# A change to a kernel

A Trainium2 kernel in raw Bass. Each change is traced through the code before it is run; then its result is given, and at the end why.

## The inputs

From the reference program:

~~~python
kernel_name = 'mk_lm_tower_d1_tok_ids1024_r4_f59bf0'
~~~

The reference program's inputs, by name, type and shape:

~~~text
x: int32 [16, 128]
L0_tok_base_weight: float32 [256, 8000]
L0_tok_lora_A: float32 [8000, 16]
L0_tok_lora_B: float32 [16, 256]
L0_attn_Wq: float32 [256, 256]
L0_attn_Wk: float32 [256, 256]
L0_attn_Wv: float32 [256, 512]
L0_attn_Wg: float32 [256, 512]
L0_attn_gk_w1: float32 [256, 16]
L0_attn_gk_w2: float32 [16, 256]
L0_attn_gk_b2: float32 [256]
L0_attn_g_norm_w: float32 [128]
L0_attn_Wo: float32 [512, 256]
L0_ffn_w1: float32 [8, 256, 704]
L0_ffn_w3: float32 [8, 256, 704]
L0_ffn_w2: float32 [8, 704, 256]
~~~

## The kernel

This version passes the check below. Parts that the changes do not touch are left out, as marked.

~~~python
import concourse.bass as bass
from concourse import mybir
from contextlib import ExitStack
B, S, D = 16, 128, 256
VOCAB, RANK = 8000, 16
H, DV, CHUNK = 4, 128, 64
DK = D // H
NV = H * DV
GATE_NORM, EPS = 16.0, 1e-5
E, F = 8, 704
P = 128
KT = D // P
TW = D + RANK
NP = B // 2
PT = 2 * S
FC = -(-F // P)
FT = F - (FC - 1) * P
POS = S // E
ET = B * POS
# ... lines 20 to 26 left out
BLK = 32
LK = 2 * BLK + RANK + 1
TABLE_LN_EXP, TABLE_SILU = 6, 18
def need(eng, sem, count):
    if isinstance(count, int) and count <= 0:
        return
    eng.wait_ge(sem, count)
def wait_apart(eng, sem, count, passed):
    need(eng, sem, count)
    eng.sem_inc(passed, 1)
def least(count, top):
    return min(count, top) if isinstance(count, int) else count
def layer_kernel(nc, ids, table, w_attn, w_o, low_rank, g_norm, w13, w2_main, w2_tail,
# ... lines 40 to 43 left out
    with ctx:
        def sb(name, shape, dt=f32):
            return ctx.enter_context(nc.sbuf_tensor(name, shape, dt))
        def sem(name):
            return ctx.enter_context(nc.semaphore(name))
        ident = sb("ident", [P, P])
        mask = sb("mask", [P, P])
        cum_w = sb("cum_w", [P, P])
        minus_half = sb("minus_half", [P, 8])
        lr_w = sb("lr_w", [3 * BLK, 2, D], f32r)
# ... lines 54 to 56 left out
        wo_hi = sb("wo_hi", [P, H, D], f32r)
        wo_lo = sb("wo_lo", [P, H, D], f32r)
# ... lines 59 to 65 left out
        G = sb("G", [P, 2, TW])
        Hres = sb("Hres", [P, B, D])
        stats = sb("stats", [P, 2, 6])
        mv = sb("mv", [P, 2, 2])
        veps = sb("veps", [P, 2])
        rstd = sb("rstd", [P, 2])
        stats2 = sb("stats2", [P, 2, 6])
        mv2 = sb("mv2", [P, 2, 2])
        veps2 = sb("veps2", [P, 2])
        rstd2 = sb("rstd2", [P, 2])
        xn = sb("xn", [P, 2, D])
        x_hi = sb("x_hi", [P, KT, PT], f32r)
        x_lo = sb("x_lo", [P, KT, PT], f32r)
        lr_x = sb("lr_x", [3 * BLK, 2, PT], f32r)
# ... lines 80 to 85 left out
        qg = sb("qg", [P, KT, PT])
        kg = sb("kg", [P, KT, PT])
        am = sb("am", [P, 2, 2, 2, P])
        sq = sb("sq", [P, NV])
        ss = sb("ss", [P, 2, H])
        ms = sb("ms", [P, 2, H])
        rr = sb("rr", [P, 2, H])
        og = sb("og", [P, 2, NV])
        o_hi = sb("o_hi", [P, 2, H, P], f32r)
        o_lo = sb("o_lo", [P, 2, H, P], f32r)
        xn2 = sb("xn2", [P, 2, D])
        x2_hi = sb("x2_hi", [P, E * KT * ET], f32r)
        x2_lo = sb("x2_lo", [P, E * KT * ET], f32r)
        s_act = am[:, :, :, :, :].rearrange("p a b c t -> p (a b c t)")
        h32 = og[:, :, :].rearrange("p a n -> p (a n)")
        h_hi = o_hi[:, :, :, :].rearrange("p a h t -> p (a h t)")
# ... lines 102 to 107 stand in the diff
        o_ps = [bank[3], bank[2]]
# ... lines 109 to 115 stand in the diff
        y_ps = [bank[3], bank[4]]
        ids_in, ids_done, consts, lr_in, wa_in, wa_rest_in, wo_in, gn_in = map(
            sem, ["ids_in", "ids_done", "consts", "lr_in", "wa_in", "wa_rest_in", "wo_in", "gn_in"])
        ids_sel = sem("ids_sel")
        gathered = [sem(f"gathered{t}") for t in range(2)]
        wa_hi_done, wa_lo_done, ones_done = sem("wa_hi_done"), sem("wa_lo_done"), sem("ones_done")
# ... lines 122 to 128 stand in the diff
        z_done = sem("z_done")
        abs_done, exp_done, ln_done, gk_done = sem("abs_done"), sem("exp_done"), sem("ln_done"), sem("gk_done")
        cum_done, epos_done, eneg_done = sem("cum_done"), sem("epos_done"), sem("eneg_done")
        q_done, k_done, qg_done, kg_done = sem("q_done"), sem("k_done"), sem("qg_done"), sem("kg_done")
        v_done, v_copied, g_done, silu_done = sem("v_done"), sem("v_copied"), sem("g_done"), sem("silu_done")
        a_done, am_done, pv_done = sem("a_done"), sem("am_done"), sem("pv_done")
        sq_done, ss_done, ms_done, rr_done = sem("sq_done"), sem("ss_done"), sem("ms_done"), sem("rr_done")
        og_done, ot_done, ohi_done, olo_done = sem("og_done"), sem("ot_done"), sem("ohi_done"), sem("olo_done")
        wo_done, h2_done, h2_stored = sem("wo_done"), sem("h2_done"), sem("h2_stored")
        bn2_done, mv2_done, veps2_done, rstd2_done, xn2_done = (
            sem("bn2_done"), sem("mv2_done"), sem("veps2_done"), sem("rstd2_done"), sem("xn2_done"))
        xt2_done, x2hi_done, x2lo_done = sem("xt2_done"), sem("x2hi_done"), sem("x2lo_done")
        raw13a_in, raw13b_in, raw2_in = (
            [sem(f"{part}_in{s}") for s in range(2)] for part in ("raw13a", "raw13b", "raw2"))
        w13_hi_done, w13_lo_done = sem("w13_hi_done"), sem("w13_lo_done")
        w2_hi_done, w2_lo_done = sem("w2_hi_done"), sem("w2_lo_done")
        up_done, act_done, mul_done, hhi_done, hlo_done, down_done = (
            sem("up_done"), sem("act_done"), sem("mul_done"), sem("hhi_done"), sem("hlo_done"), sem("down_done"))
# ... lines 147 to 167 stand in the diff
        def experts(eng, expert):
            expert(0, 0)
            expert(1, 1)
            with eng.Fori(1, E // 2) as pair:
                for s in range(2):
                    expert(pair * 2 + s, s)
        def chunk13(c):
            return (c * C13, C13 if c < FC - 1 else T13)
        def chunk2(c):
            return (W13 + c * D, D)
        def rows2(c):
            return P if c < FC - 1 else FT
        def first_chunk(i):
            return not isinstance(i, int) or 0 <= i - 2 < FC
        def first13(c):
            a, n = chunk13(c) if isinstance(c, int) else (c * C13, C13)
            return slice(a, a + n) if isinstance(c, int) else bass.ds(a, n)
        def first2(c):
            rows = slice(0, rows2(c) if isinstance(c, int) else P)
            return rows, slice(W13 + c * D, W13 + (c + 1) * D) if isinstance(c, int) else bass.ds(c * D + W13, D)
        def raw_count(e, s):
            return (e // 2 + 1) * 16 if isinstance(e, int) else (e - s) * 8 + 16
# ... lines 190 to 197 stand in the diff
            sp.dma_start(lr_raw, low_rank.rearrange("p (a n) -> p a n", a=2)).then_inc(lr_in, 16)
            wa_raw = raw[1][:, 0:KT * WCOLS].rearrange("p (k n) -> p k n", k=KT)
            wa_dram = w_attn.rearrange("(k p) n -> p k n", p=P)
            sp.dma_start(wa_raw[:, :, 0:WQK], wa_dram[:, :, 0:WQK]).then_inc(wa_in, 16)
            sp.dma_start(gn_sb[:, :], g_norm).then_inc(gn_in, 16)
            for t in range(2):
                sp.wait_ge(gathered[t], 16)
            sp.dma_start(wa_raw[:, :, WQK:WCOLS], wa_dram[:, :, WQK:WCOLS]).then_inc(wa_rest_in, 16)
            for t in range(2):
                sp.wait_ge(gathered[t], 32)
            sp.dma_start(raw[1][:, KT * WCOLS:KT * WCOLS + H * D].rearrange("p (h n) -> p h n", h=H),
                         w_o.rearrange("(h p) n -> p h n", p=P)).then_inc(wo_in, 16)
            def of_expert(w, e, cols=slice(None)):
                if isinstance(e, int):
                    return w[e, :, cols]
                return w[bass.ds(e, 1), :, cols].rearrange("e p n -> p (e n)")
            def load_expert(e, s, refill=False):
                if refill:
                    sp.wait_ge(w13_lo_done, (e - 2) * FC + FC // 2)
                sp.dma_start(raw[s][:, 0:HALF13], of_expert(w13, e, slice(0, HALF13))).then_inc(raw13a_in[s], 16)
                if refill:
                    sp.wait_ge(w13_lo_done, (e - 1) * FC)
                sp.dma_start(raw[s][:, HALF13:W13], of_expert(w13, e, slice(HALF13, W13))).then_inc(raw13b_in[s], 16)
                if refill:
                    sp.wait_ge(w2_lo_done, (e - 1) * FC)
                sp.dma_start(raw[s][:, W13:W13 + (FC - 1) * D], of_expert(w2_main, e)).then_inc(raw2_in[s], 16)
                sp.dma_start(raw[s][0:FT, W13 + (FC - 1) * D:RAW], of_expert(w2_tail, e)).then_inc(raw2_in[s], 16)
            load_expert(0, 0)
            sp.wait_ge(wa_lo_done, 3)
# ... lines 227 to 242 left out
            sp.wait_ge(x2lo_done, NP)
# ... lines 244 to 256 left out
            for s in range(2):
                sp.wait_ge(stored[s], 16 * (E // 2))
        @block.gpsimd
        def _(pool):
# ... lines 261 to 264 left out
            select(5, ident[:, :], ALU.not_equal, 1.0, 0, -1, 1)
            select(6, mask[:, :], ALU.is_ge, 0.0, 0, 1, -1)
            select(7, cum_w[0:CHUNK, :], ALU.is_ge, -1.0 / GATE_NORM, 0, 1, -1)
            select(8, cum_w[CHUNK:P, :], ALU.is_ge, 0.0, -CHUNK, 1, -1)
            pool.wait_ge(consts, 9)
            pool.wait_ge(ids_done, 3)
            def gather(j):
                if on(j):
                    for t in range(2):
# ... lines 274 to 280 stand in the diff
                            G[:, t, :], None, table,
                            bass.IndirectOffsetOnAxis(ap=ids_now[:, t:t + 1], axis=0)).then_inc(gathered[t], 16)
            def split_first(c):
                cols = first13(c)
                pool.wait_ge(w13_hi_done, c + 1)
                nc.gpsimd.tensor_tensor(e_lo[:, cols], raw[0][:, cols],
                                        e_hi[:, cols].bitcast(f32), ALU.subtract).then_inc(w13_lo_done, 1)
            def step(i):
                def second_rstd():
                    j = i - 2
                    need(pool, rstd2_done, j)
                    wait_apart(pool, mv2_done, j + 1, pool_passed)
                    nc.gpsimd.tensor_scalar(veps2[:, :], mv2[:, :, 1], 1.0, EPS, ALU.mult, ALU.add).then_inc(veps2_done, 1)
                    pool.wait_ge(veps2_done, j + 1)
                    need(pool, xn2_done, j)
                    nc.gpsimd.tensor_tensor(rstd2[:, :], veps2[:, :], minus_half[:, 0:2], ALU.pow).then_inc(rstd2_done, 1)
                if on(i - 2) and not late(i - 1):
                    second_rstd()
                if on(i + 1):
                    j = i + 1
                    need(pool, rstd_done, j)
                    wait_apart(pool, mv_done, j + 1, pool_passed)
                    nc.gpsimd.tensor_scalar(veps[:, :], mv[:, :, 1], 1.0, EPS, ALU.mult, ALU.add).then_inc(veps_done, 1)
                    pool.wait_ge(veps_done, j + 1)
                    need(pool, xn_done, j)
                    nc.gpsimd.tensor_tensor(rstd[:, :], veps[:, :], minus_half[:, 0:2], ALU.pow).then_inc(rstd_done, 1)
                    if not on(i - 1):
                        gather(j + 1)
                if on(i - 1):
                    j = i - 1
                    for t in range(2):
                        need(pool, rr_done, 2 * j + t - 1)
                        wait_apart(pool, ss_done, 2 * j + t + 1, pool_passed)
                        nc.gpsimd.tensor_scalar(ms[:, t, :], ss[:, t, :], 1.0 / DV, EPS, ALU.mult, ALU.add).then_inc(ms_done, 1)
                        pool.wait_ge(ms_done, 2 * j + t + 1)
                        need(pool, og_done, 2 * j + t - 1)
                        nc.gpsimd.tensor_tensor(rr[:, t, :], ms[:, t, :], minus_half[:, 0:H], ALU.pow).then_inc(rr_done, 1)
                    if late(j):
                        second_rstd()
                    if on(i + 1):
                        gather(i + 2)
# ... lines 322 to 333 stand in the diff
                    pool.wait_ge(w13_hi_done, (e + 1) * FC + c + 1)
                    nc.gpsimd.tensor_tensor(e_lo[:, a:a + n], raw[1 - s][:, a:a + n],
                                            e_hi[:, a:a + n].bitcast(f32), ALU.subtract).then_inc(w13_lo_done, 1)
            with pool.Fori(0, E // 2 - 1) as pair:
                for s in range(2):
                    expert(pair * 2 + s, s)
            expert(E - 2, 0)
        @block.scalar
        def _(act):
            def copy(dst, src):
                return nc.scalar.activation(dst, src, ACT.Copy)
            def table_set(n):
                act.add_instruction(mybir.InstLoadActFuncSet(
                    name=nc.get_next_instruction_name(), engine=mybir.EngineType.Activation, act_func_set_id=n))
            wa_raw = raw[1][:, 0:KT * WCOLS].rearrange("p (k n) -> p k n", k=KT)
            act.wait_ge(ones_done, 1)
            act.wait_ge(lr_in, 16)
# ... lines 351 to 359 stand in the diff
                    copy(x_hi[:, :, :].rearrange("p k n -> p (k n)"), xt_ps[:, :]).then_inc(xhi_done, 1)
                if isinstance(i, int) and i == 0:
                    act.wait_ge(wa_rest_in, 16)
                    copy(wa_hi[:, :, WQK:], wa_raw[:, :, WQK:]).then_inc(wa_hi_done, 1)
                parts = rank_parts(i)
                if parts:
                    act.wait_ge(lrx_done, i + 2)
                    need(act, lora_done, least(i + 1, NP))
                    need(act, z_done, i)
                    copy(lr_x[0:RANK, parts, :], lr_ps[:, parts, :]).then_inc(lrx_hi_done, 1)
                    act.wait_ge(lrx_hi_done, i + 2)
                    copy(lr_x[2 * BLK:2 * BLK + RANK, parts, :], lr_x[0:RANK, parts, :].bitcast(f32)).then_inc(lrx_dup_done, 1)
                if first_chunk(i):
# ... lines 373 to 376 left out
                    copy(e_hi[:, first13(c)], raw[0][:, first13(c)]).then_inc(w13_hi_done, 1)
                    rows, cols = first2(c)
                    copy(e_hi[rows, cols], raw[0][rows, cols]).then_inc(w2_hi_done, 1)
# ... lines 380 to 384 left out
                def o_high(t):
# ... lines 386 to 388 left out
                    copy(o_hi[:, t, :, :].rearrange("p h n -> p (h n)"), o_ps[t][:, :]).then_inc(ohi_done, 1)
# ... lines 390 to 398 left out
                def x2_high():
                    j = cc
                    act.wait_ge(xt2_done, j + 1)
                    copy(x2_view(x2_hi, j), xt2_src()).then_inc(x2hi_done, 1)
# ... lines 403 to 426 left out
                if on(fw):
# ... lines 428 to 433 left out
                    table_set(TABLE_SILU)
                    if not late(fw):
                        silu(fw, 0)
                    v_copy(1)
                    if not late(fw):
# ... lines 439 to 452 stand in the diff
                    act.wait_ge(raw13a_in[1 - s], raw_count(e + 1, 1 - s))
                if c == FC // 2:
                    act.wait_ge(raw13b_in[1 - s], raw_count(e + 1, 1 - s))
                act.wait_ge(up_done, e * FC + c + 1)
                copy(e_hi[:, a:a + n], raw[1 - s][:, a:a + n]).then_inc(w13_hi_done, 1)
            def w2_high(e, s, c):
# ... lines 459 to 462 left out
                copy(e_hi[0:rows2(c), a:a + n], raw[1 - s][0:rows2(c), a:a + n]).then_inc(w2_hi_done, 1)
# ... lines 464 to 485 left out
        def _(dve):
# ... lines 487 to 493 left out
            nc.vector.tensor_scalar(ids_f[:, :], ids_raw[:, :], 0.0, float(VOCAB), ALU.is_lt, ALU.mult).then_inc(ids_done, 1)
            dve.wait_ge(ids_done, 1)
            nc.vector.tensor_tensor(ids_f[:, :], ids_raw[:, :], ids_f[:, :], ALU.add).then_inc(ids_done, 1)
# ... lines 497 to 502 left out
            wo_scaled, wo_hi_done = sem("wo_scaled"), sem("wo_hi_done")
            def wa_low(part, cols):
                dve.wait_ge(wa_hi_done, part)
                nc.vector.tensor_tensor(wa_lo[:, :, cols], wa_raw[:, :, cols],
                                        wa_hi[:, :, cols].bitcast(f32), ALU.subtract).then_inc(wa_lo_done, 1)
            dve.wait_ge(lr_hi_done, 1)
            nc.vector.tensor_tensor(lr_w[2 * BLK:, :, :], lr_raw[2 * BLK:, :, :],
                                    lr_w[2 * BLK:, :, :].bitcast(f32), ALU.subtract).then_inc(lr_lo_done, 1)
            wa_low(1, slice(0, WQK))
            def norm(src, j, stats, mv, bn_done, mv_done, rstd_done, xn_done):
                for t in range(2):
                    last = nc.vector.bn_stats(stats[:, t, :], src[:, bass.ds(2 * j + t, 1), :].rearrange("p o d -> p (o d)"))
                last.then_inc(bn_done, 1)
                need(dve, rstd_done, j)
                need(dve, xn_done, j)
                wait_apart(dve, bn_done, j + 1, dve_passed)
                for t in range(2):
                    last = nc.vector.bn_aggr(mv[:, t, :], stats[:, t, :])
                last.then_inc(mv_done, 1)
            def normed(dst, src, j, mv, rstd, xn_done):
                for t in range(2):
                    last = nc.vector.tensor_scalar(
# ... lines 525 to 530 stand in the diff
                    j = bk
                    dve.wait_ge(a_done, j + 1)
                    dve.wait_ge(consts, 9)
                    need(dve, pv_done, 2 * j)
                    for r in range(2):
                        nc.vector.tensor_tensor(
# ... lines 537 to 543 stand in the diff
                                            ALU.subtract).then_inc(xlo_done, 1)
                if isinstance(i, int) and i == 0:
                    wa_low(2, slice(WQK, WCOLS))
                if on(bk):
                    mask_scores()
                def second_normed():
                    j = cc
                    dve.wait_ge(rstd2_done, j + 1)
                    need(dve, xt2_done, j)
                    normed(xn2, Hres, j, mv2, rstd2, xn2_done)
                if on(cc):
                    j = cc
                    dve.wait_ge(wo_done, j + 1)
                    rows = Hres[:, bass.ds(2 * j, 2), :]
                    nc.vector.tensor_tensor(rows, rows, wo_ps[:, :].rearrange("p (t d) -> p t d", t=2), ALU.add).then_inc(h2_done, 1)
                    need(dve, mv2_done, j)
                    wait_apart(dve, h2_done, j + 1, dve_passed)
                    norm(Hres, j, stats2, mv2, bn2_done, mv2_done, rstd2_done, xn2_done)
                parts = rank_parts(i)
                if parts:
                    dve.wait_ge(lrx_hi_done, i + 2)
                    nc.vector.tensor_tensor(lr_x[BLK:BLK + RANK, parts, :], lr_ps[:, parts, :],
                                            lr_x[0:RANK, parts, :].bitcast(f32), ALU.subtract).then_inc(lrx_lo_done, 1)
                if on(cc) and not late(bk):
                    second_normed()
                if on(en):
                    j = en
                    dve.wait_ge(lora_done, j + 1)
                    for t in range(2):
                        dve.wait_ge(gathered[t], 16 * j + 16)
# ... lines 574 to 584 left out
                def gated(t):
# ... lines 586 to 589 left out
                    for h in range(H):
                        cols = slice(h * DV, (h + 1) * DV)
                        last = nc.vector.scalar_tensor_tensor(og[:, t, cols], o_ps[t][:, cols], rr[:, t, h:h + 1],
# ... lines 593 to 600 left out
                def x2_low():
                    j = cc
                    dve.wait_ge(x2hi_done, j + 1)
                    nc.vector.tensor_tensor(x2_view(x2_lo, j), xt2_src(), x2_view(x2_hi, j).bitcast(f32),
                                            ALU.subtract).then_inc(x2lo_done, 1)
# ... lines 606 to 609 left out
                if on(fw):
# ... lines 611 to 613 left out
                    nc.vector.scalar_tensor_tensor(gk[:, :, :].rearrange("p a b -> p (a b)"), z_ps[:, :], 0.0,
                                                   lsig[:, :], ALU.min, ALU.subtract).then_inc(gk_done, 1)
# ... lines 616 to 621 left out
                if on(en):
                    j = en
                    dve.wait_ge(rstd_done, j + 1)
# ... lines 625 to 633 left out
                if on(fw):
# ... lines 635 to 638 left out
                    nc.vector.tensor_tensor(qg[:, :, :].rearrange("p k n -> p (k n)"), q_ps[:, :],
                                            e_pos[:, :, :].rearrange("p k n -> p (k n)"), ALU.mult).then_inc(qg_done, 1)
                    dve.wait_ge(eneg_done, j + 1)
                    dve.wait_ge(k_done, j + 1)
                    nc.vector.tensor_tensor(kg[:, :, :].rearrange("p k n -> p (k n)"), k_ps[:, :],
                                            e_neg[:, :, :].rearrange("p k n -> p (k n)"), ALU.mult).then_inc(kg_done, 1)
                if on(bk):
# ... lines 646 to 652 stand in the diff
                    dve.wait_ge(w2_hi_done, c + 1)
                    nc.vector.tensor_tensor(e_lo[rows, cols], raw[0][rows, cols], e_hi[rows, cols].bitcast(f32),
                                            ALU.subtract).then_inc(w2_lo_done, 1)
                if isinstance(i, int) and i == 0:
                    dve.wait_ge(wo_in, 16)
                    dve.wait_ge(gn_in, 16)
                    nc.vector.tensor_scalar(wo_raw, wo_raw, gn_sb[:, 0:1], None, ALU.mult).then_inc(wo_scaled, 1)
                    dve.wait_ge(wo_scaled, 1)
# ... lines 661 to 672 stand in the diff
                dve.wait_ge(w2_hi_done, (e + 1) * FC + c + 1)
                nc.vector.tensor_tensor(e_lo[0:r, a:a + n], raw[1 - s][0:r, a:a + n],
                                        e_hi[0:r, a:a + n].bitcast(f32), ALU.subtract).then_inc(w2_lo_done, 1)
            def result(e, s):
                dve.wait_ge(down_done, (e + 1) * FC)
                dve.wait_ge(res_in[s], (e // 2 + 1) * 16 if isinstance(e, int) else (e - s) * 8 + 16)
                need(dve, stored[s], (e // 2) * 16 if isinstance(e, int) else (e - s) * 8)
                for t in range(2):
                    last = nc.vector.tensor_tensor(y_out[:, s, t * D:(t + 1) * D], y_ps[t][:, 0:D],
                                                   h_res[:, s, t * D:(t + 1) * D], ALU.add)
                last.then_inc(y_done, 1)
            def expert(e, s, before=True, after=True):
                for c in range(FC):
# ... lines 686 to 693 left out
                    nc.vector.tensor_tensor(h32[0:r, w:w + ET], s_act[0:r, w:w + ET], up, ALU.mult).then_inc(mul_done, 1)
# ... lines 695 to 698 left out
                    nc.vector.tensor_tensor(h_lo[0:r, w:w + ET], h32[0:r, w:w + ET],
                                            h_hi[0:r, w:w + ET].bitcast(f32), ALU.subtract).then_inc(hlo_done, 1)
# ... lines 701 to 709 left out
            expert(E - 2, 0)
            expert(E - 1, 1, after=False)
            result(E - 1, 1)
        @block.tensor
        def _(pe):
            mm = nc.tensor.matmul
            def split_mm(out, w_pairs, x_pairs):
                n = len(w_pairs)
                for k, ((wh, wl), (xh, xl)) in enumerate(zip(w_pairs, x_pairs)):
                    mm(out, wh, xh, start=k == 0, stop=False)
                    mm(out, wh, xl, start=False, stop=False)
                    last = mm(out, wl, xh, start=False, stop=k == n - 1)
                return last
            COL_Q, COL_K, COL_G, COL_V = RANK, RANK + D, RANK + 2 * D, RANK + 2 * D + NV
            def weights(c0, n):
                return [(wa_hi[:, k, c0:c0 + n], wa_lo[:, k, c0:c0 + n]) for k in range(KT)]
# ... lines 726 to 734 stand in the diff
                    for t in range(2):
                        for k in range(KT):
# ... lines 737 to 754 stand in the diff
                    for t in range(2):
                        last = mm(lora_ps[:, t * D:(t + 1) * D], lr_x[0:LK, 0, t * S:(t + 1) * S], lr_w[0:LK, 0, :],
                                  start=True, stop=True)
                    last.then_inc(lora_done, 1)
                if on(cc):
                    output_projection(cc, 0)
                if on(bk):
                    j = bk
                    pe.wait_ge(kg_done, j + 1)
                    pe.wait_ge(v_copied, 2 * j + 2)
                    for t in range(2):
                        for m in range(2):
                            for r in range(2):
                                rows = slice(r * DK, (r + 1) * DK)
                                cols = slice((t * 2 + m) * P, (t * 2 + m + 1) * P)
# ... lines 770 to 786 stand in the diff
                    j = en
                    for t in range(2):
                        pe.wait_ge(gathered[t], 16 * j + 16)
# ... lines 790 to 800 stand in the diff
                    if isinstance(j, int) and j == 0:
                        pe.wait_ge(wa_lo_done, 1)
                    need(pe, silu_done, 2 * j)
                    split_mm(lr_ps[:, 1, :], weights(0, RANK), tokens(0, PT)).then_inc(lrx_done, 1)
                if on(fw):
                    j = fw
                    need(pe, qg_done, j)
                    for m in range(KT):
                        last = split_mm(q_ps[:, m * PT:(m + 1) * PT], weights(COL_Q + m * P, P), tokens(0, PT))
                    last.then_inc(q_done, 1)
                if on(fw):
                    j = fw
                    need(pe, kg_done, j)
                    for m in range(KT):
                        last = split_mm(k_ps[:, m * PT:(m + 1) * PT], weights(COL_K + m * P, P), tokens(0, PT))
                    last.then_inc(k_done, 1)
                if on(en):
                    lora()
                def values(t):
# ... lines 820 to 826 left out
                    for h in range(H):
                        last = mm(o_ps[t][:, h * DV:(h + 1) * DV], am[:, h % 2, t, h // 2, :],
                                  v_sb[:, t, h * DV:(h + 1) * DV], start=True, stop=True)
                    last.then_inc(pv_done, 1)
# ... lines 831 to 849 left out
                def o_transpose(t):
                    j = bk
                    pe.wait_ge(og_done, 2 * j + t + 1)
                    for h in range(H):
                        last = nc.tensor.transpose(o_ps[t][:, h * P:(h + 1) * P], og[:, t, h * DV:(h + 1) * DV], ident[:, :])
# ... lines 855 to 859 left out
                if on(fw):
                    j = fw
                    pe.wait_ge(lrx_dup_done, i + 2)
                    pe.wait_ge(lrx_lo_done, i + 2)
                    need(pe, am_done, 2 * j - 1)
                    for t in range(2):
                        last = mm(z_ps[:, t * D:(t + 1) * D], lr_x[0:LK, 1, t * S:(t + 1) * S], lr_w[0:LK, 1, :],
                                  start=True, stop=True)
                    last.then_inc(z_done, 1)
# ... lines 869 to 877 left out
                if on(fw):
                    j = fw
                    pe.wait_ge(gk_done, j + 1)
                    for t in range(2):
                        for m in range(KT):
                            last = mm(cum_ps[:, m * PT + t * S:m * PT + (t + 1) * S], gk[:, t, m * P:(m + 1) * P],
                                      cum_w[:, :], start=True, stop=True)
                    last.then_inc(cum_done, 1)
                if on(bk):
                    o_transpose(0)
                if on(fw):
                    v_proj(1)
                    if not late(fw):
                        output_gate(fw, 1)
# ... lines 892 to 897 stand in the diff
                pe.wait_ge(w13_lo_done, n + 1)
                need(pe, mul_done, n - 2)
                a, _ = chunk13(c)
                xs = [(x2_hi[:, bass.ds(e * KT * ET + k * ET, ET)], x2_lo[:, bass.ds(e * KT * ET + k * ET, ET)])
                      for k in range(KT)]
# ... lines 903 to 905 left out
                for g in range(parts):
                    at = [a + k * parts * P + g * P for k in range(KT)]
                    last = split_mm(gu_ps[c % 3][:, g * ET:(g + 1) * ET],
                                    [(e_hi[:, o:o + width], e_lo[:, o:o + width]) for o in at], xs)
                last.then_inc(up_done, 1)
            def down(e, c):
# ... lines 912 to 918 left out
                for t in range(2):
# ... lines 920 to 924 left out
                    last = mm(y_ps[t][:, 0:D], hl, wh, start=False, stop=c == FC - 1)
                last.then_inc(down_done, 1)
# ... lines 927 to 980 left out
~~~

## The check

Each version is built for the chip and then run in the instruction-level simulator with its race detector on. The run must end, and the outputs must be finite and agree with the reference within bounds. A version can fail by a data race, a semaphore race, a deadlock, NaN or inf, wrong values, a read of memory that it has not written, or a refusal by the build. The simulator fills memory that was never written with NaN and refuses most reads of bytes that still belong to an earlier tile.

## Change 1, to the kernel above

~~~diff
--- before.py
+++ after.py
@@ -102,6 +102,8 @@
         h_lo = o_lo[:, :, :, :].rearrange("p a h t -> p (a h t)")
         lr_raw = sq[0:3 * BLK, :].rearrange("p (a n) -> p a n", a=2)
         y_out, h_res = v_sb, sg
+        def lr_in_bank(b):
+            return b[0:RANK, :].rearrange("p (a n) -> p a n", a=2)
         bank = [ctx.enter_context(nc.psum_tensor(f"bank{n}", [P, 512], f32)) for n in range(8)]
         q_ps, k_ps = bank[0], bank[1]
         xt_ps, xt2_ps = bank[3], bank[6]
@@ -109,7 +111,7 @@
         a_ps = [bank[4], bank[5]]
         z_ps = cum_ps = bank[4]
         v_ps = bank[5]
-        lr_ps = bank[6][0:RANK, :].rearrange("p (a n) -> p a n", a=2)
+        lr_ps = lr_in_bank(bank[6])
         lora_ps = wo_ps = bank[7]
         g_ps = [bank[7], bank[6]]
         gu_ps = [bank[0], bank[1], bank[2]]
@@ -122,7 +124,7 @@
         lr_hi_done, lr_lo_done = sem("lr_hi_done"), sem("lr_lo_done")
         lrx_done, lrx_hi_done, lrx_dup_done, lrx_lo_done = (
             sem("lrx_done"), sem("lrx_hi_done"), sem("lrx_dup_done"), sem("lrx_lo_done"))
-        lt_done, lora_done, h_done = sem("lt_done"), sem("lora_done"), sem("h_done")
+        lora_done, h_done = sem("lora_done"), sem("h_done")
         bn_done, mv_done, veps_done, rstd_done, xn_done = (
             sem("bn_done"), sem("mv_done"), sem("veps_done"), sem("rstd_done"), sem("xn_done"))
         xt_done, xhi_done, xlo_done = sem("xt_done"), sem("xhi_done"), sem("xlo_done")
@@ -147,21 +149,31 @@
         res_in = [sem(f"res_in{s}") for s in range(2)]
         y_done = sem("y_done")
         stored = [sem(f"stored{s}") for s in range(2)]
+        opening = {name: sem(f"opening_{name}") for name in
+                   ("lrx", "lrx_hi", "lrx_dup", "lrx_lo", "lora", "h", "bn", "mv", "veps", "rstd", "xn", "xt", "xhi")}
+        closing = {name: sem(f"closing_{name}") for name in
+                   ("wo", "h2", "bn2", "mv2", "veps2", "rstd2", "xn2", "xt2", "x2hi")}
         dve_passed, pool_passed = sem("dve_passed"), sem("pool_passed")
         block = ctx.enter_context(nc.Block())
+        open_lr, open_lora, open_xt = [bank[6], bank[4]], [bank[7], bank[5]], [bank[3], bank[2]]
+        close_wo, close_xt2 = [bank[7], bank[5]], [bank[6], bank[4]]
         def steps(eng, step):
-            for i in (-1, 0, 1):
+            for i in (0, 1):
                 step(i)
             with eng.Fori(2, NP - 1) as i:
                 step(i)
-            for i in (NP - 1, NP, NP + 1):
+            for i in (NP - 1, NP):
                 step(i)
         def on(j):
             return not isinstance(j, int) or 0 <= j < NP
+        def opened(j):
+            return isinstance(j, int) and j == 0
         def late(j):
             return isinstance(j, int) and j == NP - 1
         def gate_bank(j, t):
             return bank[t] if late(j) else g_ps[t]
+        def of(t, first, pair):
+            return pair if t else first
         def rank_parts(i):
             parts = [p for p in range(2) if on(i + 1 - p)]
             return slice(parts[0], parts[-1] + 1) if parts else None
@@ -190,8 +202,10 @@
         def x2_view(x2, j):
             return x2[:, :].rearrange("p (e kt i j) -> p kt e i j", e=E, kt=2 * KT, i=POS)[:, :, :, :, bass.ds(j, 1)].rearrange(
                 "p kt e i j -> p kt e (i j)")
-        def xt2_src():
-            return xt2_ps[:, :].rearrange("p (kt e i) -> p kt e i", kt=2 * KT, e=E)
+        def seqs_of(b, t):
+            return b[:, :].rearrange("p (k n) -> p k n", k=KT)[:, :, t * S:(t + 1) * S]
+        def xt2_src(b=xt2_ps):
+            return b[:, :].rearrange("p (kt e i) -> p kt e i", kt=2 * KT, e=E)
         @block.sync
         def _(sp):
             sp.dma_start(ids_raw[:, :], ids).then_inc(ids_in, 16)
@@ -274,7 +288,6 @@
                         need(pool, gathered[t], 16 * j)
                     nc.gpsimd.tensor_copy(ids_now[:, :], ids_ok[:, bass.ds(j * 2, 2)]).then_inc(ids_sel, 1)
                     need(pool, h_done, j)
-                    need(pool, lt_done, j)
                     wait_apart(pool, ids_sel, j + 1, pool_passed)
                     for t in range(2):
                         nc.gpsimd.indirect_dma_start(
@@ -322,12 +335,28 @@
                 if first_chunk(i):
                     split_first(i - 2)
             gather(0)
-            for i in (-1, 0, 1):
+            for t in range(2):
+                wait_apart(pool, of(t, opening["mv"], mv_done), 1, pool_passed)
+                nc.gpsimd.tensor_scalar(veps[:, t:t + 1], mv[:, t, 1:2], 1.0, EPS, ALU.mult, ALU.add).then_inc(
+                    of(t, opening["veps"], veps_done), 1)
+                pool.wait_ge(of(t, opening["veps"], veps_done), 1)
+                nc.gpsimd.tensor_tensor(rstd[:, t:t + 1], veps[:, t:t + 1], minus_half[:, 0:1], ALU.pow).then_inc(
+                    of(t, opening["rstd"], rstd_done), 1)
+            gather(1)
+            for i in (0, 1):
                 step(i)
             with pool.Fori(2, NP - 2) as i:
                 step(i)
-            for i in (NP - 2, NP - 1, NP, NP + 1):
+            for i in (NP - 2, NP - 1, NP):
                 step(i)
+            for t in range(2):
+                pool.wait_ge(xn2_done, NP - 1)
+                wait_apart(pool, of(t, closing["mv2"], mv2_done), 1 if t == 0 else NP, pool_passed)
+                nc.gpsimd.tensor_scalar(veps2[:, t:t + 1], mv2[:, t, 1:2], 1.0, EPS, ALU.mult, ALU.add).then_inc(
+                    of(t, closing["veps2"], veps2_done), 1)
+                pool.wait_ge(of(t, closing["veps2"], veps2_done), 1 if t == 0 else NP)
+                nc.gpsimd.tensor_tensor(rstd2[:, t:t + 1], veps2[:, t:t + 1], minus_half[:, 0:1], ALU.pow).then_inc(
+                    of(t, closing["rstd2"], rstd2_done), 1)
             def expert(e, s):
                 for c in range(FC):
                     a, n = chunk13(c)
@@ -351,9 +380,20 @@
             copy(lr_w[:, :, :], lr_raw).then_inc(lr_hi_done, 1)
             act.wait_ge(wa_in, 16)
             copy(wa_hi[:, :, 0:WQK], wa_raw[:, :, 0:WQK]).then_inc(wa_hi_done, 1)
+            for t in range(2):
+                cols = slice(t * S, (t + 1) * S)
+                src = lr_in_bank(open_lr[t])
+                act.wait_ge(of(t, opening["lrx"], lrx_done), 1)
+                copy(lr_x[0:RANK, 0, cols], src[:, 0, cols]).then_inc(of(t, opening["lrx_hi"], lrx_hi_done), 1)
+                act.wait_ge(of(t, opening["lrx_hi"], lrx_hi_done), 1)
+                copy(lr_x[2 * BLK:2 * BLK + RANK, 0, cols], lr_x[0:RANK, 0, cols].bitcast(f32)).then_inc(
+                    of(t, opening["lrx_dup"], lrx_dup_done), 1)
+            for t in range(2):
+                act.wait_ge(of(t, opening["xt"], xt_done), 1)
+                copy(x_hi[:, :, t * S:(t + 1) * S], seqs_of(open_xt[t], t)).then_inc(of(t, opening["xhi"], xhi_done), 1)
             def step(i):
                 en, fw, bk, cc = i + 1, i, i - 1, i - 2
-                if on(fw):
+                if on(fw) and not opened(fw):
                     j = fw
                     act.wait_ge(xt_done, j + 1)
                     need(act, v_done, 2 * j)
@@ -439,14 +479,18 @@
                         silu(fw, 1)
                 if on(bk):
                     o_high(1)
-                if late(bk):
-                    x2_high()
-            for i in (-1, 0, 1):
+            for i in (0, 1):
                 step(i)
             with act.Fori(2, NP - 1) as i:
                 step(i)
-            for i in (NP - 1, NP, NP + 1):
+            for i in (NP - 1, NP):
                 step(i)
+            act.wait_ge(xt2_done, NP - 1)
+            copy(x2_view(x2_hi, NP - 2), xt2_src()).then_inc(x2hi_done, 1)
+            for t in range(2):
+                act.wait_ge(of(t, closing["xt2"], xt2_done), 1 if t == 0 else NP)
+                copy(x2_view(x2_hi, NP - 1)[:, t::2], xt2_src(close_xt2[t])[:, t::2]).then_inc(
+                    of(t, closing["x2hi"], x2hi_done), 1)
             def w13_high(e, s, c):
                 a, n = chunk13(c)
                 if c == 0:
@@ -525,6 +569,43 @@
                         dst[:, t, :], src[:, bass.ds(2 * j + t, 1), :].rearrange("p o d -> p (o d)"),
                         mv[:, t, 0:1], rstd[:, t:t + 1], ALU.subtract, ALU.mult)
                 last.then_inc(xn_done, 1)
+            def open_lr_low(t):
+                cols = slice(t * S, (t + 1) * S)
+                dve.wait_ge(of(t, opening["lrx_hi"], lrx_hi_done), 1)
+                nc.vector.tensor_tensor(lr_x[BLK:BLK + RANK, 0, cols], lr_in_bank(open_lr[t])[:, 0, cols],
+                                        lr_x[0:RANK, 0, cols].bitcast(f32), ALU.subtract).then_inc(
+                    of(t, opening["lrx_lo"], lrx_lo_done), 1)
+            def open_h(t):
+                dve.wait_ge(of(t, opening["lora"], lora_done), 1)
+                dve.wait_ge(gathered[t], 16)
+                nc.vector.tensor_tensor(Hres[:, t, :], G[:, t, 0:D], open_lora[t][:, t * D:(t + 1) * D],
+                                        ALU.add).then_inc(of(t, opening["h"], h_done), 1)
+            def one_bn(stats, t, row, ready, count, done):
+                wait_apart(dve, ready, count, dve_passed)
+                nc.vector.bn_stats(stats[:, t, :], Hres[:, row, :]).then_inc(done, 1)
+            def one_aggr(mv, stats, t, ready, count, done):
+                wait_apart(dve, ready, count, dve_passed)
+                nc.vector.bn_aggr(mv[:, t, :], stats[:, t, :]).then_inc(done, 1)
+            def one_normed(dst, t, row, mv, rstd, ready, count, done):
+                dve.wait_ge(ready, count)
+                nc.vector.tensor_scalar(dst[:, t, :], Hres[:, row, :], mv[:, t, 0:1], rstd[:, t:t + 1],
+                                        ALU.subtract, ALU.mult).then_inc(done, 1)
+            open_lr_low(0)
+            open_h(0)
+            open_lr_low(1)
+            for t in range(2):
+                one_bn(stats, t, t, of(t, opening["h"], h_done), 1, of(t, opening["bn"], bn_done))
+                if t == 0:
+                    open_h(1)
+                one_aggr(mv, stats, t, of(t, opening["bn"], bn_done), 1, of(t, opening["mv"], mv_done))
+            for t in range(2):
+                one_normed(xn, t, t, mv, rstd, of(t, opening["rstd"], rstd_done), 1, of(t, opening["xn"], xn_done))
+            for t in range(2):
+                cols = slice(t * S, (t + 1) * S)
+                dve.wait_ge(of(t, opening["xhi"], xhi_done), 1)
+                last = nc.vector.tensor_tensor(x_lo[:, :, cols], seqs_of(open_xt[t], t), x_hi[:, :, cols].bitcast(f32),
+                                               ALU.subtract)
+            last.then_inc(xlo_done, 1)
             def step(i):
                 en, fw, bk, cc = i + 1, i, i - 1, i - 2
                 def mask_scores():
@@ -537,7 +618,7 @@
                             am[:, r, :, :, :].rearrange("p a b t -> p (a b) t"),
                             a_ps[r][:, :].rearrange("p (n t) -> p n t", t=P),
                             mask[:, :].unsqueeze(1).broadcast_to([P, 4, P]), ALU.mult).then_inc(am_done, 1)
-                if on(fw):
+                if on(fw) and not opened(fw):
                     dve.wait_ge(xhi_done, fw + 1)
                     nc.vector.tensor_tensor(x_lo[:, :, :].rearrange("p k n -> p (k n)"), xt_ps[:, :],
                                             x_hi[:, :, :].rearrange("p k n -> p (k n)").bitcast(f32),
@@ -646,7 +727,6 @@
                     o_low(1)
                     if late(bk):
                         second_normed()
-                        x2_low()
                 if first_chunk(i):
                     c = i - 2
                     rows, cols = first2(c)
@@ -661,12 +741,36 @@
                     nc.vector.tensor_copy(wo_hi2, wo_raw).then_inc(wo_hi_done, 1)
                     dve.wait_ge(wo_hi_done, 1)
                     nc.vector.tensor_tensor(wo_lo2, wo_raw, wo_hi2.bitcast(f32), ALU.subtract).then_inc(wa_lo_done, 1)
-            for i in (-1, 0, 1):
+            for i in (0, 1):
                 step(i)
             with dve.Fori(2, NP - 1) as i:
                 step(i)
-            for i in (NP - 1, NP, NP + 1):
+            for i in (NP - 1, NP):
                 step(i)
+            row = 2 * (NP - 1)
+            def close_h2(t):
+                dve.wait_ge(of(t, closing["wo"], wo_done), 1 if t == 0 else NP)
+                nc.vector.tensor_tensor(Hres[:, row + t, :], Hres[:, row + t, :], close_wo[t][:, t * D:(t + 1) * D],
+                                        ALU.add).then_inc(of(t, closing["h2"], h2_done), 1)
+            close_h2(0)
+            one_bn(stats2, 0, row, closing["h2"], 1, closing["bn2"])
+            dve.wait_ge(x2hi_done, NP - 1)
+            nc.vector.tensor_tensor(x2_view(x2_lo, NP - 2), xt2_src(), x2_view(x2_hi, NP - 2).bitcast(f32),
+                                    ALU.subtract).then_inc(x2lo_done, 1)
+            dve.wait_ge(xn2_done, NP - 1)
+            one_aggr(mv2, stats2, 0, closing["bn2"], 1, closing["mv2"])
+            close_h2(1)
+            one_bn(stats2, 1, row + 1, h2_done, NP, bn2_done)
+            one_aggr(mv2, stats2, 1, bn2_done, NP, mv2_done)
+            dve.wait_ge(xt2_done, NP - 1)
+            for t in range(2):
+                one_normed(xn2, t, row + t, mv2, rstd2, of(t, closing["rstd2"], rstd2_done), 1 if t == 0 else NP,
+                           of(t, closing["xn2"], xn2_done))
+            for t in range(2):
+                dve.wait_ge(of(t, closing["x2hi"], x2hi_done), 1 if t == 0 else NP)
+                last = nc.vector.tensor_tensor(x2_view(x2_lo, NP - 1)[:, t::2], xt2_src(close_xt2[t])[:, t::2],
+                                               x2_view(x2_hi, NP - 1)[:, t::2].bitcast(f32), ALU.subtract)
+            last.then_inc(x2lo_done, 1)
             def w2_low(e, s, c):
                 a, n = chunk2(c)
                 r = rows2(c)
@@ -726,9 +830,43 @@
             def tokens(c0, n):
                 return [(x_hi[:, k, c0:c0 + n], x_lo[:, k, c0:c0 + n]) for k in range(KT)]
             pe.wait_ge(consts, 9)
+            def output_projection(j, t, wo_ps=wo_ps):
+                if isinstance(j, int) and j == 0:
+                    pe.wait_ge(wa_lo_done, 3)
+                need(pe, silu_done, min(2 * j + 3, 2 * NP - 2 + 2 * late(j)) if isinstance(j, int) else 2 * j + 3)
+                pe.wait_ge(olo_done, 2 * j + t + 1)
+                return split_mm(wo_ps[:, t * D:(t + 1) * D],
+                                [(o_hi[:, t, h, :], o_lo[:, t, h, :]) for h in range(H)],
+                                [(wo_hi[:, h, :], wo_lo[:, h, :]) for h in range(H)])
+            def xt2(j):
+                pe.wait_ge(xn2_done, j + 1)
+                pe.wait_ge(lrx_lo_done, least(j + 4, NP + 1))
+                need(pe, x2lo_done, j)
+                for t in range(2):
+                    for k in range(KT):
+                        last = nc.tensor.transpose(xt2_ps[:, k * PT + t * S:k * PT + (t + 1) * S],
+                                                   xn2[:, t, k * P:(k + 1) * P], ident[:, :])
+                last.then_inc(xt2_done, 1)
+            for t in range(2):
+                cols = slice(t * S, (t + 1) * S)
+                pe.wait_ge(gathered[t], 16)
+                nc.tensor.transpose(lr_in_bank(open_lr[t])[:, 0, cols], G[:, t, D:TW], ident[:, :]).then_inc(
+                    of(t, opening["lrx"], lrx_done), 1)
+                if t == 0:
+                    pe.wait_ge(lr_lo_done, 1)
+                pe.wait_ge(of(t, opening["lrx_dup"], lrx_dup_done), 1)
+                pe.wait_ge(of(t, opening["lrx_lo"], lrx_lo_done), 1)
+                mm(open_lora[t][:, t * D:(t + 1) * D], lr_x[0:LK, 0, cols], lr_w[0:LK, 0, :],
+                   start=True, stop=True).then_inc(of(t, opening["lora"], lora_done), 1)
+            for t in range(2):
+                pe.wait_ge(of(t, opening["xn"], xn_done), 1)
+                for k in range(KT):
+                    last = nc.tensor.transpose(open_xt[t][:, k * PT + t * S:k * PT + (t + 1) * S],
+                                               xn[:, t, k * P:(k + 1) * P], ident[:, :])
+                last.then_inc(of(t, opening["xt"], xt_done), 1)
             def step(i):
                 en, fw, bk, cc = i + 1, i, i - 1, i - 2
-                if on(fw):
+                if on(fw) and not opened(fw):
                     j = fw
                     pe.wait_ge(xn_done, j + 1)
                     need(pe, olo_done, 2 * j - 3)
@@ -737,18 +875,8 @@
                             last = nc.tensor.transpose(xt_ps[:, k * PT + t * S:k * PT + (t + 1) * S],
                                                        xn[:, t, k * P:(k + 1) * P], ident[:, :])
                     last.then_inc(xt_done, 1)
-                def output_projection(j, t):
-                    if isinstance(j, int) and j == 0:
-                        pe.wait_ge(wa_lo_done, 3)
-                    need(pe, silu_done, min(2 * j + 3, 2 * NP - 2 + 2 * late(j)) if isinstance(j, int) else 2 * j + 3)
-                    pe.wait_ge(olo_done, 2 * j + t + 1)
-                    return split_mm(wo_ps[:, t * D:(t + 1) * D],
-                                    [(o_hi[:, t, h, :], o_lo[:, t, h, :]) for h in range(H)],
-                                    [(wo_hi[:, h, :], wo_lo[:, h, :]) for h in range(H)])
                 def lora():
                     j = en
-                    if isinstance(j, int) and j == 0:
-                        pe.wait_ge(lr_lo_done, 1)
                     pe.wait_ge(lrx_dup_done, i + 2)
                     pe.wait_ge(lrx_lo_done, i + 2)
                     need(pe, h2_done, j - 2)
@@ -770,17 +898,6 @@
                                 last = mm(a_ps[r][:, cols], kg[rows, m, t * S:(t + 1) * S],
                                           qg[rows, m, t * S:(t + 1) * S], start=True, stop=True)
                     last.then_inc(a_done, 1)
-                def xt2(j):
-                    pe.wait_ge(xn2_done, j + 1)
-                    pe.wait_ge(lrx_lo_done, least(j + 4, NP + 1))
-                    need(pe, x2lo_done, j)
-                    for t in range(2):
-                        for k in range(KT):
-                            last = nc.tensor.transpose(xt2_ps[:, k * PT + t * S:k * PT + (t + 1) * S],
-                                                       xn2[:, t, k * P:(k + 1) * P], ident[:, :])
-                    last.then_inc(xt2_done, 1)
-                if late(cc):
-                    xt2(cc - 1)
                 if on(cc):
                     output_projection(cc, 1).then_inc(wo_done, 1)
                 if on(en):
@@ -790,11 +907,7 @@
                     need(pe, silu_done, 2 * i)
                     need(pe, lrx_lo_done, i + 1)
                     for t in range(2):
-                        last = nc.tensor.transpose(lr_ps[:, 0, t * S:(t + 1) * S], G[:, t, D:TW], ident[:, :])
-                    last.then_inc(lt_done, 1)
-                    if not on(fw):
-                        pe.wait_ge(lt_done, j + 1)
-                        pe.sem_inc(lrx_done, 1)
+                        nc.tensor.transpose(lr_ps[:, 0, t * S:(t + 1) * S], G[:, t, D:TW], ident[:, :])
                 if on(fw):
                     j = fw
                     pe.wait_ge(xlo_done, j + 1)
@@ -892,6 +1005,17 @@
                 if on(bk):
                     o_transpose(1)
             steps(pe, step)
+            output_projection(NP - 1, 0, close_wo[0]).then_inc(closing["wo"], 1)
+            xt2(NP - 2)
+            output_projection(NP - 1, 1, close_wo[1]).then_inc(wo_done, 1)
+            for t in range(2):
+                pe.wait_ge(of(t, closing["xn2"], xn2_done), 1 if t == 0 else NP)
+                if t == 0:
+                    pe.wait_ge(x2lo_done, NP - 1)
+                for k in range(KT):
+                    last = nc.tensor.transpose(close_xt2[t][:, k * PT + t * S:k * PT + (t + 1) * S],
+                                               xn2[:, t, k * P:(k + 1) * P], ident[:, :])
+                last.then_inc(of(t, closing["xt2"], xt2_done), 1)
             pe.wait_ge(x2lo_done, NP)
             def up(e, c):
                 n = e * FC + c
~~~

### Trace

1. The hunks, in order.
   - `lr_in_bank(b)` is factored out; `lr_ps` is still bank 6, rows 0:16.
   - `lt_done` goes, with its wait in `gather` and its increment on PE.
   - 13 `opening` and 9 `closing` semaphores appear. New bank pairs: `open_lr` 6/4, `open_lora` 7/5, `open_xt` 3/2, `close_wo` 7/5, `close_xt2` 6/4.
   - `steps` runs 0..NP instead of -1..NP+1 (NP=8), with new helpers `opened`, `of`, `seqs_of` and `xt2_src(b)`.
   - Pool, ACT, DVE and PE each get a prologue for pair 0 and an epilogue for pair 7, split by sequence t. The t=0 half signals `opening`/`closing`; the t=1 half signals the ordinary semaphore.
   - The `x2_high`, `x2_low` and `xt2(cc-1)` calls for pair 6 move behind the loops. `output_projection` and `xt2` move out of `step`.

2. Counts after the prologue. The old step -1 left each of `lrx, lrx_hi, lrx_dup, lrx_lo, lora, h, bn, mv, veps, rstd, xn` at 1, and step 0 added `xt`, `xhi`, `xlo` for pair 0. Now t=1 raises each of the first 13 once, and `last.then_inc(xlo_done, 1)` raises `xlo_done` once. Step 0 then waits `lrx_done >= 2` on ACT, `xlo_done >= 1` on PE and `mv_done >= 2` on Pool, which agrees. A middle trip, i=4, is unchanged: `lrx_done >= 6`. At i=7, `lrx_done` reaches 9 as before.

3. Does the prologue deadlock?
   - PE t=0 transposes G into bank 6. ACT copies hi and dup. DVE `open_lr_low(0)` follows `wa_low(1)`, which needs only `wa_in` and ACT's copy. PE multiplies into bank 7 and DVE runs `open_h(0)`.
   - PE t=1 transposes into bank 4 without waiting for `open_h(0)`. ACT copies, DVE `open_lr_low(1)` runs, PE multiplies into bank 5, and `open_h(1)` sits behind `one_bn(0)`, which needs only `opening["h"]`.
   - Pool takes mv t=0, then t=1, then `gather(1)`, which needs `h_done >= 1`. DVE normalises, PE transposes, ACT and DVE split.
   No engine waits for something placed behind its own wait.

4. Does losing `lt_done` let a gather overwrite G under a PE transpose? `gather(j)` waits `h_done >= j`. For pair j-1, h follows `lora_done`. The lora matmul follows `pe.wait_ge(lrx_dup_done, i + 2)`, and dup follows `lrx_done`, raised by `split_mm(lr_ps[:, 1, :], ...)`, issued after the transposes. The Trainium skill's TensorE page says matmuls start and complete in program order, and a transpose is a matmul in transpose mode. For pair 0 the chain is `opening["lrx"]` or `lrx_done`, then dup, then lora, then h. Closed.

5. Prologue banks. Bank 6 is next written in step 0 by the pair 1 transposes, after `need(pe, lrx_lo_done, i + 1)` = 1. DVE raises that at t=1, after its t=0 read, and ACT's reads precede the DVE reads through `lrx_hi`. Banks 2, 3, 4, 5 and 7 are reused after `pe.wait_ge(xlo_done, j + 1)`, raised by the last DVE operation of the prologue; the lora, z and v uses come after that wait. While ACT reads bank 2, DVE reads bank 3. No two engines share a bank at one time.

6. Data placement. PE writes `open_xt[t]` at `k*PT + t*S`; `seqs_of(b, t)` splits into (k, n) with n=256 and takes t*S onwards: the same columns. The lora output at `t*D` is read at `t*D`. `lr_x` rows 0:81: rows 0:16 and 64:80 are written by ACT's two copies and rows 32:48 by DVE's `open_lr_low`; the filler and ones rows come from left-out lines, and ACT begins with `act.wait_ge(ones_done, 1)`. `lr_w` is covered by `lr_lo_done`.

7. Can Pool overwrite `veps` in step 0 while its t=0 pow still reads it? It waits `rstd_done >= 1`, the t=1 pow. It also waits `mv_done >= 2`, raised by DVE after `one_normed(..., opening["rstd"], ...)` in its queue, so the t=0 pow has completed. `rstd` itself is guarded by `xn_done >= 1`. Order holds by explicit semaphores.

8. Last trips. Step 8 has bk=7 and cc=6. Old step 9 had only cc=7, plus `xt2(6)`; `first_chunk(9)` gives c=7, outside FC=6. Pool's `second_rstd` for pair 6 stays in step 8 through `late(j)`. Pair 7 moves to the epilogue, where t=1 takes `wo, h2, bn2, mv2, veps2, rstd2, xn2, xt2, x2hi` from 7 to 8; `x2lo_done` gets 7 from pair 6 and 8 from pair 7, as `pe.wait_ge(x2lo_done, NP)` wants.

9. Epilogue deadlock?
   - PE: wo t=0 needs `silu_done >= 16` and `olo_done >= 15`; `xt2(6)` needs `xn2_done >= 7` (step 8's `second_normed`), `lrx_lo_done >= 9` and `x2lo_done >= 6`; then wo t=1 needs `olo_done >= 16`.
   - ACT: `xt2_done >= 7`, copy.
   - DVE: h2 t=0, bn, `x2hi_done >= 7`, x2_lo, aggr, h2 t=1, bn, aggr.
   - Pool: each mv2 half in turn. DVE then normalises, and PE transposes t=0 after `x2lo_done >= 7`, already issued by DVE.
   The order is acyclic.

10. Epilogue reuse. Bank 7 was last read by the pair 6 h2 addition, which DVE issues before `o_low(0)`, so `olo_done >= 15` covers it; `silu_done` covers gate reads. Bank 5 held v and scores: the mask product precedes `o_low` on DVE, and `v_copied >= 16` was awaited. Bank 4 held cum and scores: ACT's exponentials precede `kg`, DVE's mask precedes `olo`. Bank 6 is rewritten after `x2lo_done >= 7`. Experts take banks 0-4 after `x2lo_done >= 8`.

11. Epilogue SBUF. `stats2` is rewritten after step 8's `rstd2_done >= 7` wait on DVE, which follows the earlier aggregation. `mv2` has `dve.wait_ge(xn2_done, NP - 1)`; `xn2` has `dve.wait_ge(xt2_done, NP - 1)`; `veps2` and `rstd2` have `pool.wait_ge(xn2_done, NP - 1)`. RAW on Hres goes through `closing["h2"]` and `h2_done`.

12. The `[:, t::2]` slices. kt has 4 values, ordered k*2+t; t::2 gives 0,2 or 1,3, matching columns `k*PT + t*S`. Destination dims are (2, 8, 16), three free dims as before, and the source is the same shape. Together both halves fill all four kt.

13. Semaphore races: each t=0 half has its own semaphore, so a wait for 1 or for NP has one producer. The wait `xn2_done >= 7`, made twice by Pool, cannot see the count 8 early, because 8 depends on Pool's own t=1 pow. Roughly 115 semaphores stay under the 256 on the core, of which some are reserved. GpSimd's new operands are SBUF only. How left-out lines used step -1 or step 9 cannot be read.

14. Nothing found fails. The riskiest new access is the reuse of banks 4 and 5 by the epilogue and the removed `lt_done`; `olo_done` and the lrx-lora-h chain close them. The forecast is a pass, with the residue in unseen lines.

Verdict before the run: it passes the check (chance of passing: 84 in 100).

### Result

The version passed the check.

## Why change 1 passed

A near version deadlocked:

~~~text
DeadlockException: Deadlock detected!
simulate(): machine quiescent with 6 timeline(s) still parked — deadlock:
  Core 0: PE waits for PL, PL waits for PE.
  The program has branches, so an instruction said to be still to come may never run.
  Core 0: PE is stuck at I-2048 (EventSemaphore, just before kernel.py:911): gathered0 (Sem109) is 16 and must be >= 32. PL I-267 (DMACopy, kernel.py:294) would add 16, but comes 2 instructions after I-264, where PL is stuck; 3 more instructions would add to it.
[cut]
~~~

From that version to this one:

~~~diff
--- before.py
+++ after.py
@@ -125,5 +125,5 @@
         lrx_done, lrx_hi_done, lrx_dup_done, lrx_lo_done = (
             sem("lrx_done"), sem("lrx_hi_done"), sem("lrx_dup_done"), sem("lrx_lo_done"))
-        lt_done, lora_done, h_done = sem("lt_done"), sem("lora_done"), sem("h_done")
+        lora_done, h_done = sem("lora_done"), sem("h_done")
         bn_done, mv_done, veps_done, rstd_done, xn_done = (
             sem("bn_done"), sem("mv_done"), sem("veps_done"), sem("rstd_done"), sem("xn_done"))
@@ -289,5 +289,4 @@
                     nc.gpsimd.tensor_copy(ids_now[:, :], ids_ok[:, bass.ds(j * 2, 2)]).then_inc(ids_sel, 1)
                     need(pool, h_done, j)
-                    need(pool, lt_done, j)
                     wait_apart(pool, ids_sel, j + 1, pool_passed)
                     for t in range(2):
@@ -909,6 +908,5 @@
                     need(pe, lrx_lo_done, i + 1)
                     for t in range(2):
-                        last = nc.tensor.transpose(lr_ps[:, 0, t * S:(t + 1) * S], G[:, t, D:TW], ident[:, :])
-                    last.then_inc(lt_done, 1)
+                        nc.tensor.transpose(lr_ps[:, 0, t * S:(t + 1) * S], G[:, t, D:TW], ident[:, :])
                 if on(fw):
                     j = fw
~~~

The place most easily broken is the removed pair `need(pool, lt_done, j)` and `last.then_inc(lt_done, 1)`. `gather` must still not overwrite `G` under a PE transpose, and `need(pool, h_done, j)` keeps that. The h addition waits for the lora matmul, which waits for `lrx_dup_done`. The copies behind that wait for `lrx_done` (pair 0: `opening["lrx"]` and `lrx_done`), raised by PE work at or after the transposes. The TensorE page has matmuls complete in program order.

The near version kept `lt_done`, but the new prologue transposes never raise it. Its first increment comes in step 0, pair 1, behind `pe.wait_ge(gathered[t], 16 * j + 16)`, that is 32. The new prologue's `gather(1)` needs `lt_done` at 1 before it issues the DMA that would bring 32. The message shows this cycle: gathered0 is 16 and must be 32, and the DMACopy I-267 stands behind the parked I-264. The cut message does not name I-264, but it says that PL waits for PE, and of the waits in `gather` only `lt_done` is raised by PE. The rule comes from the code: a wait needs an increment that does not itself depend on the waiter getting past that wait.

The trace in hindsight. Step 4 decided it: it found the lrx, dup, lora, h chain that makes `lt_done` redundant. Step 3 walked the prologue through `gather(1)` and found no cycle, though it did not note that a kept `lt_done` wait would close one. Recounted and right: 13 and 9 new semaphores, `lrx_done` 6 at i=4 and 9 at i=7, `silu_done` 16, `olo_done` 15 and 16, FC=6, and 115 printed semaphores. Steps 6 and 10 lean on left-out lines (the filler and ones rows of `lr_x`; the bodies of `o_low` and the gate and exponential waits). The pass settles those for the simulator only; a chip was not run.

To carry over. When a loop's first trip is peeled into a prologue, list every semaphore that trip raised and check that the peeled code raises it before the first wait on it. Before dropping such a wait, trace another chain that still orders the same reads before the overwrite.
